# A change to a kernel

A Trainium2 kernel in raw Bass. Each change is traced through the code before it is run; then its result is given, and at the end why.

## The inputs

From the reference program:

~~~python
kernel_name = 'mk_recurrent_d4_jaxref_r8_e2b9bb'
~~~

The reference program's inputs, by name, type and shape:

~~~text
L0_attn_x: float32 [8, 256, 128]
L0_attn_qk_w: float32 [128, 256]
L0_attn_qk_b: float32 [256]
L0_attn_lepe_w: float32 [3, 128, 128]
L0_attn_lepe_b: float32 [128]
L0_ffn_in_proj_w: float32 [384, 128]
L0_ffn_in_proj_b: float32 [384]
L0_ffn_out_w: float32 [128, 128]
L0_ffn_out_b: float32 [128]
L0_ffn_ln1_g: float32 [128]
L0_ffn_ln1_b: float32 [128]
L0_ffn_router_w: float32 [8, 128]
L0_ffn_router_b: float32 [8]
L0_ffn_w1: float32 [8, 128, 128]
L0_ffn_b1: float32 [8, 128]
L0_ffn_w2: float32 [8, 128, 128]
L0_ffn_b2: float32 [8, 128]
L0_ffn_ln2_g: float32 [128]
L0_ffn_ln2_b: float32 [128]
L1_attn_ln_scale: float32 [128]
L1_attn_ln_bias: float32 [128]
L1_attn_W_hidden: float32 [128, 512]
L1_attn_b_hidden: float32 [512]
L1_attn_W_qk: float32 [128, 128]
L1_attn_b_qk: float32 [128]
L1_attn_os_weight: float32 [2, 128]
L1_attn_os_bias: float32 [2, 128]
L1_attn_W_out: float32 [256, 128]
L1_attn_b_out: float32 [128]
L1_ffn_Wr: float32 [128, 8]
L1_ffn_br: float32 [8]
L1_ffn_W1: float32 [8, 128, 512]
L1_ffn_b1: float32 [8, 512]
L1_ffn_W2: float32 [8, 512, 128]
L1_ffn_b2: float32 [8, 128]
L1_ffn_gamma: float32 [128]
L1_ffn_beta: float32 [128]
L1_ffn_token_mask: int32 [4, 256]
L2_attn_Wq: float32 [128, 128]
L2_attn_bq: float32 [128]
L2_attn_Wk: float32 [128, 128]
L2_attn_bk: float32 [128]
L2_attn_Wv: float32 [128, 128]
L2_attn_bv: float32 [128]
L2_ffn_wf: float32 [128, 128]
L2_ffn_uf: float32 [128, 128]
L2_ffn_bf: float32 [128]
L2_ffn_wi: float32 [128, 128]
L2_ffn_ui: float32 [128, 128]
L2_ffn_bi: float32 [128]
L2_ffn_wc: float32 [128, 128]
L2_ffn_uc: float32 [128, 128]
L2_ffn_bc: float32 [128]
L2_ffn_wo: float32 [128, 128]
L2_ffn_uo: float32 [128, 128]
L2_ffn_bo: float32 [128]
L2_ffn_in_c: float32 [128]
L3_attn_Wr: float32 [128, 2]
L3_attn_br: float32 [2]
L3_attn_step_bias: float32 [3]
L3_attn_ln1_g: float32 [128]
L3_attn_ln1_b: float32 [128]
L3_attn_ln2_g: float32 [128]
L3_attn_ln2_b: float32 [128]
L3_attn_ls1: float32 [128]
L3_attn_ls2: float32 [128]
L3_attn_Wqkv: float32 [128, 384]
L3_attn_Wout: float32 [128, 128]
L3_attn_Wgate: float32 [128, 128]
L3_attn_Win_ssm: float32 [128, 256]
L3_attn_conv_w: float32 [128, 1, 4]
L3_attn_conv_b: float32 [128]
L3_attn_Wout_ssm: float32 [128, 128]
L3_attn_Wg: float32 [128, 8]
L3_attn_W1: float32 [8, 128, 256]
L3_attn_W2: float32 [8, 256, 128]
L3_attn_W3: float32 [8, 128, 256]
L3_ffn_norm_scale: float32 [128]
L3_ffn_gate_w: float32 [128, 8]
L3_ffn_gate_b: float32 [8]
L3_ffn_mlp1_w: float32 [8, 128, 512]
L3_ffn_mlp1_b: float32 [8, 512]
L3_ffn_mlp2_w: float32 [8, 256, 128]
L3_ffn_mlp2_b: float32 [8, 128]
~~~

## The kernel

This version passes the check below. Parts that the changes do not touch are left out, as marked.

~~~python
import numpy as np
import concourse.bass as bass
from concourse import mybir
from concourse.alu_op_type import AluOpType as ALU
F32 = mybir.dt.float32
BF16 = mybir.dt.bfloat16
I32 = mybir.dt.int32
ACT = mybir.ActivationFunctionType
AX = mybir.AxisListType.X
P = 128
C = 128
NB, NS = 8, 256
NT = NB * NS // P
TOK = NB * NS
# ... lines 15 to 18 left out
TILES = 40
NOWHERE = 65536.0
class Mark:
    def __init__(self, total, sem, step):
        self.total, self.sem, self.step = total, sem, step
        self.base = total[0]
    def up(self):
        self.total[0] += 1
        return self.sem, self.step
    def at(self, k):
        return self.sem, (self.base + k + 1) * self.step
    def now(self):
        return self.sem, self.total[0] * self.step
# ... lines 32 to 40 left out
    for _ in range(idle):
# ... lines 42 to 47 left out
def grow(ap, n):
    return ap.unsqueeze(1).broadcast_to((ap.shape[0], n, ap.shape[1]))
def grow_in(ap, n):
    return ap.unsqueeze(2).broadcast_to((ap.shape[0], ap.shape[1], n))
class Pack:
    def __init__(self, fields):
        self.at, n = {}, 0
        for name, width in fields:
            self.at[name] = (n, n + width)
            n += width
        self.width = n
    def on(self, tensor, start=0):
# ... lines 60 to 72 left out
W1 = [("hidden", 512), ("qk", 128), ("out", 256), ("router", 8), ("ln_g", 1), ("ln_b", 1), ("qk_b", 1),
      ("osw", 2), ("osb", 2), ("gate_b", 2), ("gamma", 1), ("beta", 1), ("b1", 32), ("w1", 4096), ("w2", 4096)]
R1 = [("hidden_b", 512), ("out_b", 128), ("router_b", 8), ("b2", 1024)]
W2 = [("wq", 128), ("wk", 128), ("wv", 128), ("wf", 128), ("wi", 128), ("wc", 128), ("uf", 128), ("ui", 128),
# ... lines 77 to 85 stand in the diff
    "square0_gate_mm square0_v_mm square0_qk_mm square0_scores square0_av square0_out_mm "
# ... lines 87 to 114 left out
class Net:
    def __init__(self, nc, ins, out):
        self.nc, self.ins, self.out, self.signals, self.same = nc, ins, out, {}, {}
# ... lines 118 to 121 left out
        sb = self.sbuf
        self.x = sb("x", [P, NT, C])
        self.xn = sb("xn", [P, NT, C])
        self.xT = sb("xT", [P, NB, NS + 2])
        self.s = sb("s", [P, NT, C])
        self.g = sb("g", [P, NT, C])
        self.t1_ids = sb("t1", [P, NT, C + 1])
        self.t1 = self.t1_ids[:, :, 0:C]
        self.tT = sb("tT", [P, TOK])
        self.work = sb("work", [P, 10496])
        self.c = Pack(CONSTS).on(sb("consts", [P, Pack(CONSTS).width]))
        w0, r0, w1, r1, w2, r2, w3, r3 = (Pack(f) for f in (W0, R0, W1, R1, W2, R2, W3, R3))
# ... lines 134 to 137 left out
        self.w3, self.r3 = w3.on(wts, 0), r3.on(wts, w3.width)
        w2s = sb("weights2", [P, w2.width + r2.width])
        self.w2, self.r2 = w2.on(w2s, 0), r2.on(w2s, w2.width)
        a = w3.width + r3.width
        self.beyond = wts[:, a:a + TOK + NT]
        self.stats = sb("stats", [P, NT, 6])
# ... lines 144 to 151 left out
        self.ei = sb("ei", [P, E], I32)
        self.vi = sb("vi", [P, NT], I32)
        self.digits = sb("digits", [P, 8], I32)
        self.tie = sb("tie", [P, NT, E])
# ... lines 156 to 161 stand in the diff
        dt = nc.dram_tensor
        tiles = (24, 1, 40, 40)
        self.xs = [dt(f"xs{n}", (t * P, C + (n != 1)), F32, kind="Internal").ap() for n, t in enumerate(tiles)]
        self.ys = [dt(f"ys{n}", (t * P, C), F32, kind="Internal").ap() for n, t in enumerate((16, 32, 32, 32))]
        self.rows = dt("rows", (TOK, C), F32, kind="Internal").ap()
        self.parts = [dt(f"{n}_parts", (3 * 8, NB, 16 * NS), BF16, kind="Internal").ap() for n in "qk"]
        self.D, self.A, self.G = self.sig("dve_step"), self.sig("act_step"), self.sig("pool_step")
    def sbuf(self, name, shape, dt=F32):
        return self.nc.alloc_sbuf_tensor(name, shape, dt)
    def sig(self, name, step=1):
        name = self.same.get(name, name)
        if name not in self.signals:
            self.signals[name] = ([0], self.nc.alloc_semaphore(f'{len(self.signals)}_{name}'))
        return Mark(*self.signals[name], step)
    def bank(self, i, n=512):
        return self.banks[:, i * 512:i * 512 + n]
# ... lines 178 to 185 left out
class Stage:
    def __init__(self, n):
        self.n, self.c, nc = n, n.c, n.nc
        self.tensor, self.vector, self.scalar, self.gpsimd, self.sync = nc.tensor, nc.vector, nc.scalar, nc.gpsimd, nc.sync
        self.D, self.A, self.G = n.D, n.A, n.G
        self.setup()
    def setup(self):
        pass
# ... lines 194 to 199 left out
    def pool(self):
        yield
    def sp(self):
        yield
class Later:
    def __init__(self, stage, idle):
        self.stage, self.idle = stage, idle
# ... lines 207 to 212 left out
    def pool(self):
        return self.stage.pool()
    def sp(self):
        return later(self.stage.sp(), self.idle)
class Start(Stage):
    def setup(self):
        n = self.n
        n.x_in = [n.sig(f"x_in{q}", 16) for q in range(4)]
        n.c_in, n.zeroed, n.edge = n.sig("consts_in", 16), n.sig("zeroed"), n.sig("edge")
        n.w_in = {w: n.sig(f"{w}_in", 16) for w in ("w0", "r0", "w1", "r1", "w2", "r2", "w3", "r3")}
        n.cleared = [n.sig(f"cleared{i}", 16) for i in range(4)]
    def load(self, name, pack, rows=False):
# ... lines 225 to 227 left out
        n, sp = self.n, self.sync
# ... lines 229 to 235 left out
        for i, tiles in enumerate((24, 32, 40, 40)):
# ... lines 237 to 251 left out
class Load3(Start):
    def setup(self):
        pass
    def sp(self):
        n, sp = self.n, self.sync
        sp.wait_ge(*n.gate_made.at(3))
        self.load("w3", n.w3)
        self.load("r3", n.r3, True)
        yield
    def pool(self):
        yield
def rsqrt_steps(v, D, out, var, t, vi):
# ... lines 264 to 267 left out
    for _ in range(3):
# ... lines 269 to 271 left out
        v.scalar_tensor_tensor(out=t, in0=t, scalar=-0.5, in1=var, op0=ALU.mult, op1=ALU.mult).then_inc(*D.up())
# ... lines 273 to 278 stand in the diff
    def setup(self):
        n = self.n
        self.factors, self.rows_d, self.rows_a = n.sig("norm_factors"), n.sig("norm_rows_d"), n.sig("norm_rows_a")
        self.gained_d, self.gained_p = n.sig("norm_gained_d"), n.sig("norm_gained_p")
    def done(self, t):
        if self.gain is not None:
            return self.gained_d.at(0) if t < 11 else self.gained_p.at(0)
        return self.rows_a.at(t // 3) if t % 3 == 2 else self.rows_d.at(t - t // 3)
    def tile(self, t):
        for s in self.source(t):
            self.vector.wait_ge(*s)
# ... lines 290 to 296 stand in the diff
        v.wait_ge(*D.now())
        v.tensor_tensor(diff, st[:, :, 1], st[:, :, 4], ALU.subtract).then_inc(*D.up())
# ... lines 299 to 326 left out
    def act(self):
# ... lines 328 to 332 left out
        for t in range(2, NT, 3):
            a.activation(self.dst[:, t, :], self.src[:, t, :], ACT.Identity, bias=nmr[:, t:t + 1],
                         scale=rstd[:, t:t + 1]).then_inc(*self.rows_a.up())
            yield
    def pool(self):
        if self.gain is not None:
            g, G, d = self.gpsimd, self.G, self.dst[:, 11:NT, :]
# ... lines 340 to 342 left out
            g.wait_ge(*G.now())
            g.tensor_tensor(d, d, grow(self.bias, NT - 11), ALU.add).then_inc(*self.gained_p.up())
        yield
class Norms(Stage):
    def __init__(self, n, once, twice, source):
        self.once, self.twice, self.source = once, twice, source
        super().__init__(n)
    def setup(self):
        n = self.n
        self.factors, self.rows_d, self.rows_a = n.sig("norm_factors"), n.sig("norm_rows_d"), n.sig("norm_rows_a")
    def once_done(self, t):
        return self.rows_d.at(t)
    def twice_done(self, t):
# ... lines 356 to 363 stand in the diff
    def on_dve(self, dst, which, t):
        rstd, nmr = self.factor(which, t)
        self.vector.tensor_scalar(dst[:, t, :], self.n.x[:, t, :], rstd, nmr, ALU.mult, ALU.add).then_inc(*self.rows_d.up())
    def on_act(self, dst, which, t):
        rstd, nmr = self.factor(which, t)
        self.scalar.activation(dst[:, t, :], self.n.x[:, t, :], ACT.Identity, bias=nmr, scale=rstd).then_inc(*self.rows_a.up())
# ... lines 370 to 372 left out
        n, v, D, st = self.n, self.vector, self.D, self.n.stats
# ... lines 374 to 412 left out
    def __init__(self, n, src, dst, source, gain=None, bias=None, free=(), banks=(0, 1, 2, 3), pe_free=(), by_dve=(0, 2)):
        self.src, self.dst, self.source, self.gain, self.bias = src, dst, source, gain, bias
        self.by_dve = () if gain is not None else by_dve
        self.free, self.use_banks, self.pe_free = free, banks, pe_free
        super().__init__(n)
    def setup(self):
        n = self.n
        self.turned, self.out_d, self.out_a = n.sig("turned"), n.sig("turned_out_d"), n.sig("turned_out_a")
    def done(self, q):
        if q in self.by_dve:
            return self.out_d.at(self.by_dve.index(q))
        return self.out_a.at([p for p in range(4) if p not in self.by_dve].index(q))
# ... lines 425 to 463 left out
    def __init__(self, n, src, dst, plain, source, gain, bias, free):
        self.plain = plain
        super().__init__(n, src, dst, source, gain, bias, free)
# ... lines 467 to 487 left out
    def setup(self):
        n = self.n
        self.lg_mm, self.lg, self.top, self.asked, self.summed, self.placed, self.tiles, self.t_exp = (
            n.sig(f"route_{s}") for s in ("logits_mm", "logits", "top", "asked", "summed", "placed", "tiles", "exp"))
# ... lines 492 to 504 left out
        n, v, D = self.n, self.vector, self.D
# ... lines 506 to 526 left out
        n, v, D, t = self.n, self.vector, self.D, self.n.v[9][:, :]
# ... lines 528 to 547 left out
        n, v, D, ps = self.n, self.vector, self.D, self.n.bank(bank)
# ... lines 549 to 561 left out
        v, D, u = self.vector, self.D, self.n.k8[3][:, :, :]
# ... lines 563 to 566 left out
    def dve_slots(self, ohs, route, bank, pause=0):
        n, v, D = self.n, self.vector, self.D
        idx, gates, expert_of = n.routes[route]
# ... lines 570 to 572 left out
        at = n.k8[6][:, :, :]
        for _ in range(pause):
# ... lines 575 to 577 left out
        rounded, end, base = (n.e8[i][:, :] for i in range(3))
# ... lines 579 to 601 left out
    def __init__(self, n, name, rows, table, route, fan, sources, limit=None, second=None, ids=None, pace=None):
        self.ids, self.pace = ids, pace
        self.rows, self.table, self.route, self.fan, self.sources, self.limit = rows, table, route, fan, sources, limit
        self.second = second
        super().__init__(n)
        self.sent = n.sig(f"sent_{name}", 16)
    def done(self):
        return self.sent.at(NT * self.fan - 1)
# ... lines 610 to 631 left out
    def __init__(self, n, outs, table, sources, name):
        self.outs, self.table, self.sources = outs, table, sources
        super().__init__(n)
        self.got = [n.sig(f"back_{name}{q}", 16) for q in range(4)]
    def done(self, t):
        return self.got[t // 4].at(len(self.outs) - 1)
    def sp(self):
        sp = self.sync
# ... lines 640 to 648 left out
    def __init__(self, n, function):
        self.function = function
        super().__init__(n)
# ... lines 652 to 657 left out
    def __init__(self, n, source, gain, bias):
        self.source, self.gain, self.bias = source, gain, bias
        super().__init__(n)
    def setup(self):
        n = self.n
        self.turned, self.silu, self.back, self.made = (n.sig(f"gate_{s}") for s in ("turned", "silu", "back", "made"))
        n.gate_made = self.made
    def done(self, t):
        return self.made.at(t // 4)
# ... lines 667 to 686 left out
        n, v, D = self.n, self.vector, self.D
# ... lines 688 to 697 left out
class Gate(Stage):
    def __init__(self, n, sources):
        self.sources = sources
        super().__init__(n)
    def setup(self):
        n = self.n
        self.silu = n.sig("gate_silu")
        n.gate_d, n.gate_p = n.sig("gate_d"), n.sig("gate_p")
        self.made_d, self.made_p = n.gate_d, n.gate_p
    def done(self, t):
        return self.made_d.at(0) if t < 11 else self.made_p.at(0)
# ... lines 709 to 714 left out
    def dve(self):
        n, v, D, sl = self.n, self.vector, self.D, slice(0, 11)
# ... lines 717 to 719 left out
        v.tensor_tensor(n.x[:, sl, :], n.x[:, sl, :], n.g[:, sl, :], ALU.add).then_inc(*self.made_d.up())
        yield
    def pool(self):
        n, g, G, sl = self.n, self.gpsimd, self.G, slice(11, NT)
        g.wait_ge(*self.silu.at(0))
        g.tensor_tensor(n.g[:, sl, :], n.g[:, sl, :], n.s[:, sl, :], ALU.mult).then_inc(*G.up())
        g.wait_ge(*G.now())
# ... lines 727 to 743 stand in the diff
                                                    "product2", "y"))
        at = [0]
        def part(w):
# ... lines 747 to 764 stand in the diff
        if self.route is None:
# ... lines 766 to 773 left out
    def on_act(self, n):
        return self.NF == 2 or (self.NF == 4 and n % 2 == 1)
    def rows_in(self, n):
        a, u = self.scalar, n % 4
# ... lines 778 to 785 stand in the diff
        bank, tb, mb, yb = self.n.bank, self.turn_banks, self.mid_bank, self.y_banks
# ... lines 787 to 789 left out
        def turn(n):
            if n < N:
                if n >= len(tb):
                    pe.wait_ge(*self.xT.at(n - len(tb)))
# ... lines 794 to 823 left out
    def act(self):
        a, N, NF = self.scalar, self.TILES, self.NF
# ... lines 826 to 829 left out
        def turned(n):
            if n < N:
# ... lines 832 to 841 stand in the diff
            a.wait_ge(*self.A.now())
        a.activation(self.n.scrap[:, :], self.n.scrap[:, :], self.BUSY).then_inc(*self.A.up())
        for n in range(N + 4):
            if 0 <= n - 2 < N:
                self.act_end(n - 2)
            if 0 <= n - 3 < N and self.on_act(n - 3):
# ... lines 848 to 851 left out
                a.activation(self.at_[m % 4][:, 0:128 * NF], self.n.bank(self.mid_bank + m % 4, 128 * NF),
                             ACT.Copy).then_inc(*self.aT_a.up())
# ... lines 854 to 858 left out
    def dve(self):
        v, N, NF = self.vector, self.TILES, self.NF
# ... lines 861 to 863 left out
        for n in range(N + 4):
# ... lines 865 to 868 left out
            if 0 <= n - 3 < N and not self.on_act(n - 3):
# ... lines 870 to 872 left out
                v.wait_ge(*self.a_turned.at(m))
# ... lines 874 to 884 stand in the diff
                self.dve_mid(n, off.get(n))
# ... lines 886 to 904 stand in the diff
        pass
# ... lines 906 to 908 left out
        pass
# ... lines 910 to 916 stand in the diff
    def dve_mid(self, n, off):
        v, u, F = self.vector, n % 4, self.F
# ... lines 919 to 923 left out
    def act_mid(self, n):
        a, u, F = self.scalar, n % 4, self.F
# ... lines 926 to 928 left out
        a.activation(self.ha[u][:, 0:F], self.hm[u][:, 0:F], ACT.Gelu).then_inc(*self.a.up())
# ... lines 930 to 932 left out
class FullExperts(Stage):
    CAP = 320
    def __init__(self, n, table, sources, mapped, rows):
        self.table, self.sources, self.mapped, self.map = table, sources, mapped, rows
        super().__init__(n)
    def setup(self):
        n = self.n
        self.row_in = [n.sig(f"full_in{e}", 16) for e in range(E)]
        self.back = n.sig("full_back", 16)
        self.turned, self.xT, self.prod1, self.a, self.prod2, self.y = (
            n.sig(f"expert_{s}") for s in ("turned", "xT", "product1", "a", "product2", "y"))
        w, flat = n.work, [a[:, :, :].rearrange("p t c -> p (t c)") for a in (n.g, n.t1_ids)]
        self.rows = [flat[k // NT][:, k % NT * 128:k % NT * 128 + 128] for k in range(20)]
        self.yb = [w[:, 128 * k:128 * k + 128] for k in range(20)]
        self.hT = [w[:, 5632 + 640 * i:6272 + 640 * i] for i in range(2)]
        self.hid = [w[:, 6912 + 1280 * i:8192 + 1280 * i].rearrange("p (f n) -> p f n", f=4) for i in range(2)]
    def done(self):
        return [self.back.at(19)]
    @staticmethod
    def tiles(e):
        first = 5 * (e // 2) + 3 * (e % 2)
        return range(first, first + 3 - e % 2)
    def answers(self, e):
        at = 0
# ... lines 957 to 1058 left out
        t1, g = (a[:, :, :].rearrange("p t c -> p (t c)") for a in (n.t1_ids, n.g))
        self.prods = [w[:, 8192:9216], t1[:, 0:1024], g[:, 0:1024], w[:, 9216:10240], t1[:, 1024:2048], g[:, 1024:2048]]
        self.mx, self.sm = w[:, 10240:10368], w[:, 10368:10496]
    def done(self, q):
        return self.ctx.at(q)
# ... lines 1064 to 1067 left out
        before = sum(self.pooled(i) for i in range(k))
# ... lines 1069 to 1081 left out
        n, pe, c, wq, bank = self.n, self.tensor, self.c, self.n.w0["qkv"], self.n.bank
        pe.wait_ge(*n.w_in["w0"].at(0))
        for i, (part, j) in enumerate(self.PROJ):
# ... lines 1085 to 1127 left out
        n, v, D = self.n, self.vector, self.D
        v.wait_ge(*n.w_in["w0"].at(0))
        for i, (part, j) in enumerate(self.PROJ):
# ... lines 1131 to 1159 left out
        for i, (part, j) in enumerate(self.PROJ):
# ... lines 1161 to 1190 left out
    def __init__(self, n, source):
        self.source = source
        super().__init__(n)
# ... lines 1194 to 1197 left out
        at = [3600]
        def part(w):
            at[0] += w
            return n.work[:, at[0] - w:at[0]]
# ... lines 1202 to 1212 left out
        n, pe, bank = self.n, self.tensor, self.n.bank
# ... lines 1214 to 1266 left out
        n, v, D, c = self.n, self.vector, self.D, self.c
        two = lambda a: a.rearrange("p (b n) -> p b n", n=NS)
# ... lines 1269 to 1301 left out
                v.tensor_tensor(self.mz[:, 2 * j:2 * j + 2, :], grow(c["heads"], 2), grow_in(self.km[:, 2 * j:2 * j + 2], 8),
                                ALU.mult).then_inc(*self.kv.up())
        yield
class LocalConv(Stage):
    def __init__(self, n, out):
        self.out = out
        super().__init__(n)
    def setup(self):
        n = self.n
        self.mm, self.s, self.biased = n.sig("conv_mm"), n.sig("conv_rows"), n.sig("conv_biased")
    def done(self, j):
        return self.biased.at(j)
# ... lines 1314 to 1338 left out
    def __init__(self, n, features, conv):
        self.f, self.conv = features, conv
        super().__init__(n)
    def setup(self):
        n = self.n
        self.out_mm, self.s, self.freed = n.sig("linear_out_mm"), n.sig("linear_rows"), n.sig("linear_freed")
        self.zz = n.work[:, 9824:9856].rearrange("p (r h) -> p r h", h=8)
        self.o = n.work[:, 9856:10368]
    def done(self):
        return self.s.at(3)
# ... lines 1349 to 1362 left out
        n, v, D = self.n, self.vector, self.D
        heads = lambda a: a.rearrange("p (r h e) -> p r h e", r=4, e=16)
        rows = lambda a: a.rearrange("p (r c) -> p r c", c=C)
# ... lines 1366 to 1378 left out
    def __init__(self, n, heads):
        self.heads = heads
        super().__init__(n)
    def setup(self):
        n = self.n
        self.mm, self.added = n.sig("mha_out_mm"), n.sig("mha_out_added")
# ... lines 1385 to 1400 left out
    def __init__(self, n, free):
        self.turn, self.free = n.turn, free
        super().__init__(n)
# ... lines 1404 to 1409 left out
        n, v, D = self.n, self.vector, self.D
# ... lines 1411 to 1425 left out
        n, v, D = self.n, self.vector, self.D
# ... lines 1427 to 1434 left out
    n.turn = Turn(n, n.xn, lambda q: n.xT[:, 2 * q:2 * q + 2, 1:1 + NS], n.norm0.done, free=[n.edge.at(0)], pe_free=[n.c_in.at(0)])
    n.run(n.turn)
    heads = HeadsAttention(n)
    n.run(heads)
    out = HeadsOut(n, heads)
    norm = Norm(n, n.t1, n.t1, lambda t: [out.added.at(t)], n.r0["ln1_g"], n.r0["ln1_b"])
    n.run(out, norm)
    conv = LocalConv(n, out)
    n.run(conv)
    n.turn = Turn(n, n.t1, lambda q: n.tT[:, q * 512:(q + 1) * 512], norm.done, free=[out.mm.at(NT - 1)])
# ... lines 1445 to 1447 left out
    sent = Dispatch(n, "0", n.t1_ids, n.xs[0], 0, 1, [n.cleared[0].at(0), route.placed.at(0)], ids=n.t1_ids[:, :, C])
    features = LinearFeatures(n, route.asked.at(0))
    n.run(sent, features)
    experts = GeluExperts(n, n.xs[0], n.ys[0], [sent.done(), route.tiles.at(0), features.kv.at(3)], n.w0["w1"], n.w0["w2"], n.r0["b1"], n.r0["b2"], 0, 128)
    experts.turn_banks, experts.y_banks, experts.mid_bank = (2,), (7,), 3
# ... lines 1453 to 1463 left out
    def __init__(self, n, lane, batches, late):
        self.lane, self.batches, self.late = lane, batches, late
        super().__init__(n)
# ... lines 1467 to 1476 left out
    def done(self):
        return self.rows.at(len(self.batches) - 1)
# ... lines 1479 to 1572 left out
class RowMap(Stage):
    TILES = TOK * 5 // 4 // P
    def __init__(self, n, placed):
        self.placed = placed
        super().__init__(n)
    def setup(self):
# ... lines 1579 to 1586 left out
        N = self.TILES
# ... lines 1588 to 1793 left out
    def __init__(self, n, sources):
        self.sources = sources
        super().__init__(n)
        self.kept = n.sig("rows_kept", 16)
    def sp(self):
        n, sp = self.n, self.sync
        for s in self.sources:
            sp.wait_ge(*s)
        sp.dma_start(n.rows.rearrange("(t p) c -> p t c", p=P), n.xn[:, :, :]).then_inc(*self.kept.up())
        yield
# ... lines 1804 to 1844 left out
    def __init__(self, n, lane, batches):
        self.lane, self.batches = lane, batches
        super().__init__(n)
# ... lines 1848 to 1856 left out
    def done(self):
        return self.rows.at(len(self.batches) - 1)
# ... lines 1859 to 1940 left out
    def setup(self):
        self.mm, self.n.rotated = self.n.sig("rotary_weights_mm"), self.n.sig("rotary_weights")
# ... lines 1943 to 2053 left out
class HeadSpace(Stage):
    ROWS, FILLED = 96, 48
# ... lines 2056 to 2266 left out
    def sp(self):
        for _ in range(2):
            yield
        for half in range(2):
            self.n.heads.sp_maxima(0, half)
            yield
class ConvWeights(Stage):
    def setup(self):
        n = self.n
        self.made = n.sig("gates3_edge")
        self.taps = [n.xn[:, m, :] for m in range(4)]
        self.gate_w = n.e8[3][:, :]
    def pool(self):
        n, g = self.n, self.gpsimd
        g.wait_ge(*n.w_in["w3"].at(0))
        g.wait_ge(*n.w_in["r3"].at(0))
        for q in range(4):
            g.wait_ge(*n.turn.done(q))
# ... lines 2285 to 2290 stand in the diff
        n = self.n
        (self.lg_mm, self.lg, self.alpha, self.h, self.told, self.x_mm, self.sg, self.gated, self.z_mm, self.z,
         self.xc, self.out_mm, self.rows, self.g_mm, self.g) = (n.sig(f"gates3_{s}") for s in (
             "logits_mm", "logits", "alpha", "halt", "halt_weight", "x_mm", "sigmoid", "conv", "z_mm", "z", "product",
# ... lines 2295 to 2299 left out
    def pe(self):
        n, pe, w3, bank = self.n, self.tensor, self.n.w3, self.n.bank
# ... lines 2302 to 2310 left out
        for j in range(4):
# ... lines 2312 to 2321 left out
            pe.matmul(bank(2), w3["ssm"][:, 128:256], X, start=True, stop=True).then_inc(*self.z_mm.up())
# ... lines 2323 to 2328 stand in the diff
            pe.wait_ge(*self.z.at(j))
            for q in range(4):
                ins = pe.matmul(bank(2)[:, q * 128:(q + 1) * 128], tile(4 * j + q), w3["gate"], start=True, stop=True)
            ins.then_inc(*self.g_mm.up())
            yield
    def act(self):
        n, a, r3 = self.n, self.scalar, self.n.r3
        h = n.v[14][:, :]
        rows = lambda x: x.rearrange("p (r c) -> p r c", c=C)
# ... lines 2338 to 2343 stand in the diff
                a.wait_ge(*self.told.at(0))
                a.activation(h, self.hl[:, :, 1], ACT.Sigmoid, bias=r3["step_b"][:, 1:2]).then_inc(*self.h.up())
# ... lines 2346 to 2348 left out
            a.activation(self.sgb, n.bank(1), ACT.Sigmoid, bias=n.w3["conv_b"]).then_inc(*self.sg.up())
            a.wait_ge(*self.z_mm.at(j))
            a.activation(self.zb, n.bank(2), ACT.Sigmoid).then_inc(*self.z.up())
            yield
            yield
            if j == 0:
                a.wait_ge(*n.ffn_route.lg.at(0))
            a.wait_ge(*self.out_mm.at(j))
            a.activation(n.s[:, 4 * j:4 * j + 4, :], rows(n.bank(1)), ACT.Copy).then_inc(*self.rows.up())
            a.wait_ge(*self.g_mm.at(j))
            a.activation(n.g[:, 4 * j:4 * j + 4, :], rows(n.bank(2)), ACT.Sigmoid).then_inc(*self.g.up())
            yield
    def dve(self):
        n, v, D, w3, r3 = self.n, self.vector, self.D, self.n.w3, self.n.r3
        rem, wsum, h = n.v[13][:, :], n.wsum, n.v[14][:, :]
        v.wait_ge(*n.w_in["r3"].at(0))
        v.wait_ge(*self.lg_mm.at(0))
        v.tensor_tensor(self.hl, n.bank(3, NT * 2).rearrange("p (t n) -> p t n", n=2), grow(r3["halt_b"], NT), ALU.add).then_inc(*self.lg.up())
# ... lines 2367 to 2434 left out
class HeadsSoftmax(Stage):
    def setup(self):
        self.h = self.n.heads
# ... lines 2438 to 2499 left out
    def dve(self):
# ... lines 2501 to 2504 left out
        for s in range(128 + 9):
# ... lines 2506 to 2525 left out
            if m >= 0 and m % 16 == 15:
                mb = m // 16
# ... lines 2528 to 2533 stand in the diff
        for s in self.free:
            a.wait_ge(*s)
        a.wait_ge(*self.A.now())
        a.activation(n.scrap[:, :], n.scrap[:, :], ACT.Exp).then_inc(*self.A.up())
        for s in range(128 + 9):
            if s < 128:
# ... lines 2540 to 2542 left out
                a.activation(h.PT[s % 8], bank(2 + s % 3), ACT.Exp, scale=float(np.float32(8.0) ** np.float32(-0.5))).then_inc(*h.exp.up())
            m = s - 2
            if m >= 0 and m % 8 == 7 and m < 128:
# ... lines 2546 to 2549 left out
                a.activation(h.oTb[half], bank(6 + half), ACT.Copy).then_inc(*h.oT.up())
            m = s - 6
            if m >= 0 and m % 16 == 15:
# ... lines 2553 to 2555 left out
                a.activation(h.otTb, bank(5, 256), ACT.Copy).then_inc(*h.otT.up())
# ... lines 2557 to 2559 left out
    def pool(self):
        n, g, G, h = self.n, self.gpsimd, self.G, self.h
# ... lines 2562 to 2576 stand in the diff
            sp.wait_ge(*s)
        for s in range(128):
# ... lines 2579 to 2581 left out
            if s % 8 == 7 and s < 96:
                b, half = s // 16 + 2, s % 16 // 8
                sp.wait_ge(*h.pass2.at(s))
                for u in (b // 2 * 2, b // 2 * 2 + 1):
                    sp.wait_ge(*h.put_done(u))
# ... lines 2587 to 2619 stand in the diff
        self.less, self.p2, self.exps = (self.n.sig(f"route3_{s}") for s in ("less", "p2", "exps"))
# ... lines 2621 to 2633 left out
    def dve(self):
        n, v, D = self.n, self.vector, self.D
        lg, gates = n.k8[0][:, :, :], n.routes[0][1]
# ... lines 2637 to 2654 left out
        v.tensor_tensor(gates[:, 0, :], Z, sm, ALU.mult).then_inc(*D.up())
# ... lines 2656 to 2662 stand in the diff
        n = self.n
        self.gain = n.w3["norm"]
        self.sum, self.glu, self.lin = n.sig("ffn_sum"), n.sig("ffn_glu"), n.sig("ffn_lin")
    def dve_mid(self, n, off):
# ... lines 2667 to 2671 left out
        v.tensor_tensor(hm, self.n.bank(2 + u), self.n.r3["mlp1_b"][:, bass.ds(off * 4, 512)], ALU.add).then_inc(*self.sum.up())
        v.wait_ge(*self.sum.at(n))
        v.tensor_scalar(hm[:, 0:256], hm[:, 0:256], 7.0, None, ALU.min).then_inc(*self.glu.up())
        v.tensor_scalar(hm[:, 256:512], hm[:, 256:512], 7.0, -7.0, ALU.min, ALU.max).then_inc(*self.lin.up())
    def act_mid(self, n):
# ... lines 2677 to 2680 left out
        a.activation(self.ha[u][:, 256:512], self.hm[u][:, 0:256], ACT.Silu, scale=self.ALPHA).then_inc(*self.mid.up())
# ... lines 2682 to 2689 left out
    def dve_out(self, n, off):
# ... lines 2691 to 2698 stand in the diff
            a.wait_ge(*self.a.at(n - 4))
        a.wait_ge(*self.prod1.at(n))
        a.activation(self.hm[u][:, 0:256], self.n.bank(2 + u, 256), ACT.Silu).then_inc(*self.mid.up())
# ... lines 2702 to 2707 left out
    def dve_out(self, n, off):
        self.vector.tensor_copy(self.answer(n), self.n.bank(6 + n % 2, 128)).then_inc(*self.y.up())
class FfnGate(Stage):
    def __init__(self, n, rows, got, idle):
        self.rows, self.got, self.idle = rows, got, idle
        super().__init__(n)
    def setup(self):
        n = self.n
        self.ffn, self.silu = n.sig("end_ffn"), n.sig("end_silu")
    def dve(self):
        n, v, D = self.n, self.vector, self.D
        gates = n.routes[1][1]
# ... lines 2720 to 2759 left out
    def __init__(self, n, rows, got):
        self.rows, self.got = rows, got
        super().__init__(n)
    def setup(self):
        n = self.n
        self.first, self.made = n.sig("end_first"), n.sig("end_rows")
        self.stored = n.sig("stored", 16)
# ... lines 2767 to 2793 left out
def layer3(n, before):
    norms = Norms(n, None, n.beyond.rearrange("p (t c) -> p t c", c=C + 1)[:, :, 0:C], lambda t: [before.done(t)])
    n.run(norms)
    route, parts, gates = RouteFfn(n), HeadParts(n), Gates3(n)
# ... lines 2798 to 2800 left out
    n.run(parts, route, Later(gates, 3), Later(FirstMaxima(n), 7))
    softmax = HeadsSoftmax(n)
    sent3 = Dispatch(n, "3", route.rows_ids, n.xs[3], 1, 2, [n.cleared[3].at(0), route.placed.at(1)], ids=route.rows_ids[:, :, C],
# ... lines 2804 to 2816 stand in the diff
    sent2 = Dispatch(n, "2", n.t1_ids, n.xs[2], 0, 2, [n.cleared[2].at(0), mix.placed.at(1)], ids=n.t1_ids[:, :, C])
    n.run(sent2)
    ffn = FfnExperts(n, n.xs[3], n.ys[3], [sent3.done(), mix.placed.at(1)], n.w3["mlp1"], n.w3["mlp2"], 1)
    n.run(ffn)
    xt = n.xT[:, :, :].rearrange("p b n -> p (b n)")[:, 0:NT * C]
# ... lines 2822 to 2828 stand in the diff
    got = Back(n, rows, n.ys[2], experts.done(), "mix")
    n.run(got)
    n.run(Ending(n, rows, got))
def build(nc, ins, out):
    n = Net(nc, ins, out.rearrange("(t p) c -> p t c", p=P))
    before = layer0(n)
    before = layer1(n, before)
    n.run(Load3(n))
    before = layer2(n, before)
# ... lines 2838 to 2870 left out
def packed(fields, values):
    return np.ascontiguousarray(np.concatenate([np.asarray(values[n], np.float32).reshape(-1, w) for n, w in fields], axis=1))
def lay_out(a):
    T = np.transpose
# ... lines 2875 to 2877 left out
    A, B = g("L0_attn_"), g("L0_ffn_")
# ... lines 2879 to 2889 left out
    A, B = g("L1_attn_"), g("L1_ffn_")
# ... lines 2891 to 2896 left out
    A, B = g("L2_attn_"), g("L2_ffn_")
# ... lines 2898 to 2903 left out
    A, B = g("L3_attn_"), g("L3_ffn_")
    qkv = A("Wqkv")
    w13 = np.stack([T(A("W1"), (1, 0, 2)), T(A("W3"), (1, 0, 2))], axis=2).reshape(C, 4096)
    halves = np.r_[0:512:2, 1:512:2]
    o["w3"] = packed(W3, {
# ... lines 2909 to 2919 stand in the diff
def kernel(**inputs):
    import concourse.bacc as bacc
    from concourse.bass_utils import run_bass_kernel_spmd
# ... lines 2923 to 2929 left out
~~~

## The check

Each version is built for the chip and then run in the instruction-level simulator with its race detector on. The run must end, and the outputs must be finite and agree with the reference within bounds. A version can fail by a data race, a semaphore race, a deadlock, NaN or inf, wrong values, a read of memory that it has not written, or a refusal by the build. The simulator fills memory that was never written with NaN and refuses most reads of bytes that still belong to an earlier tile. The race detector takes semaphore waits and drains, with what follows from them, as order. Queue order serves between TensorE's matmuls and transposes, except in the row-tile case below; on another engine it does not order a compute instruction's write after an earlier compute instruction's read, whatever the distance. It also counts as data races, when nothing orders them, two engines on one PSUM bank and 32-partition quadrant, reads included; two matmuls from different row tiles of one tiling mode into one bank and quadrant; and two Pool instructions in which different Q7 cores both read or both write the same 16 partitions, the cores being counted from each operand's start partition. A wait on an engine's compute instruction covers its earlier compute instructions. Most reads of SBUF or PSUM bytes last written under another tensor's name are refused, padding included.

## Change 1, to the kernel above

~~~diff
--- before.py
+++ after.py
@@ -77,9 +77,9 @@
       ("uc", 128), ("wo", 128), ("uo", 128), ("bq", 1), ("bk", 1), ("bf", 1), ("bi", 1), ("bc", 1), ("c0", 1)]
 R2 = [("bv", 128), ("bo", 128)]
 W3 = [("q", 128), ("k", 128), ("v", 128), ("gate", 128), ("ssm", 256), ("ssm_out", 128), ("attn_out", 128),
-      ("halt", 2), ("router", 8), ("gate_w", 8), ("ln_g", 1), ("ln_b", 1), ("norm", 1), ("conv_b", 1),
+      ("halt", 2), ("router", 8), ("gate_w", 8), ("ln_g", 1), ("ln_b", 1), ("norm", 1), ("conv_b", 1), ("ln2_g", 1), ("ln2_b", 1),
       ("w13", 4096), ("w2", 2048), ("mlp1", 4096), ("mlp2", 2048)]
-R3 = [("ln2_g", 128), ("ln2_b", 128), ("ls1", 128), ("ls2", 128), ("halt_b", 2), ("step_b", 3), ("conv_w", 512),
+R3 = [("ls1", 128), ("ls2", 128), ("halt_b", 2), ("step_b", 3), ("conv_w", 512),
       ("gate_b", 8), ("mlp1_b", 4096), ("mlp2_b", 1024)]
 SAME_PE = (
     "mha_projected mha_v_mm mha_used linear_qk linear_swapped linear_k_turned linear_kv_mm linear_out_mm mha_out_mm conv_mm",
@@ -156,6 +156,7 @@
         self.chosen = sb("chosen", [P, NT, E])
         self.zero = sb("zero", [P, C + 1])
         self.bf16_ones = sb("bf16_ones", [P, 128])[:, :]
+        self.keep = sb("keep", [P, NT])
         self.back_to = sb("back_to", [P, 2 * TILES], I32)
         self.norm_factor = sb("norm_factor", [P, 4, NT])
         self.banks = nc.alloc_psum_tensor("banks", [P, 8 * 512], F32)
@@ -273,6 +274,7 @@
         v.wait_ge(*D.now())
         v.scalar_tensor_tensor(out=out, in0=t, scalar=1.5, in1=out, op0=ALU.add, op1=ALU.mult).then_inc(*D.up())
 class Norm(Stage):
+    tiles = range(NT)
     def __init__(self, n, src, dst, source, gain=None, bias=None, free=()):
         self.src, self.dst, self.source, self.gain, self.bias, self.free = src, dst, source, gain, bias, free
         super().__init__(n)
@@ -290,7 +292,7 @@
     def dve(self):
         n, v, D, st = self.n, self.vector, self.D, self.n.stats
         diff, both, q, var, rstd, nmr = (n.v[i][:, :] for i in range(6))
-        for t in range(NT):
+        for t in self.tiles:
             self.tile(t)
             v.bn_stats(st[:, t, :], self.src[:, t, :]).then_inc(*D.up())
             yield
@@ -356,8 +358,8 @@
         if self.once is not None:
             return self.rows_a.at(t)
         return self.rows_a.at(t // 3) if t % 3 == 2 else self.rows_d.at(t - t // 3)
-    def late_done(self):
-        return self.rows_a.at(NT // 3 + NT - 1)
+    def late_done(self, t):
+        return self.rows_a.at(NT // 3 + t)
     def factor(self, which, t):
         f = self.n.norm_factor
         return f[:, which, t:t + 1], f[:, 2 + which, t:t + 1]
@@ -727,17 +729,17 @@
         g.tensor_tensor(n.x[:, sl, :], n.x[:, sl, :], n.g[:, sl, :], ALU.add).then_inc(*self.made_p.up())
         yield
 class Experts(Stage):
-    F, NF, TILES = 128, 1, 24
+    F, NF, TILES = 128, 1, 23
     BUSY = ACT.Gelu
     turn_banks, mid_bank, y_banks = (0, 1), 2, (6, 7)
     def __init__(self, n, xs, ys, sources, weights1, weights2, route=None, before=None):
         self.xs, self.ys, self.sources, self.w1, self.w2, self.route, self.before = xs, ys, sources, weights1, weights2, route, before
         super().__init__(n)
-    RETURNS, gain = 0, 1.0
+    RETURNS, gain, bias = 8, 1.0, 0.0
     def setup(self):
         n = self.n
         self.row_in = [n.sig(f"expert_in{u}", 16) for u in range(4)]
-        self.row_out = [n.sig(f"expert_{'back' if self.RETURNS else 'out'}{u}", 16) for u in range(self.RETURNS // 4 or 4)]
+        self.row_out = [n.sig(f"expert_back{u}", 16) for u in range(self.RETURNS // 4)]
         self.to = n.sig("expert_to")
         (self.turned, self.xT, self.prod1, self.mid, self.a, self.a_turned, self.aT_d, self.aT_a, self.prod2,
          self.y) = (n.sig(f"expert_{s}") for s in ("turned", "xT", "product1", "middle", "a", "a_turned", "aT_d", "aT_a",
@@ -747,18 +749,17 @@
             at[0] += w
             return n.work[:, at[0] - w:at[0]]
         self.rows, self.hT, self.hm, self.ha, self.at_ = ([part(w) for _ in range(4)]
-                                                          for w in (C + (self.RETURNS > 0), C, self.F, self.F, self.F))
-        self.yb = [part(C) for _ in range(self.RETURNS or 4)]
-        self.first = self.before.first + self.TILES if self.before else 0
+                                                          for w in (C + 1, C, self.F, self.F, self.F))
+        self.yb = [part(C) for _ in range(self.RETURNS)]
+        self.groups = -(-self.TILES // 4)
+        self.first = self.before.first + 4 * self.before.groups if self.before else 0
     def done(self):
-        if self.RETURNS:
-            return [self.returned(g) for g in range(self.TILES // 4 - self.RETURNS // 4, self.TILES // 4)]
-        return [self.row_out[u].at((self.TILES - 1 - u) // 4) for u in range(4)]
+        last = self.first // 4 + self.groups
+        return [self.returned(g) for g in range(last - len(self.row_out), last)]
     def returned(self, g):
-        if g < 0:
-            return self.before.returned(self.before.TILES // 4 + g)
-        every = self.RETURNS // 4
-        return self.row_out[(self.first // 4 + g) % every].at(4 * (g // every) + 3)
+        every = len(self.row_out)
+        return self.row_out[g % every].at(sum(4 if (k + 1) % self.groups else self.TILES - 4 * self.groups + 4
+                                              for k in range(g % every, g + 1, every)) - 1)
     def answer(self, n):
         return self.yb[(self.first + n) % len(self.yb)]
     def offset(self, eng, n):
@@ -778,8 +779,7 @@
         if n < self.TILES:
             if n >= 4:
                 a.wait_ge(*self.turned.at(n - 4))
-                if self.RETURNS:
-                    a.wait_ge(*self.to.at(n - 4))
+                a.wait_ge(*self.to.at(n - 4))
             a.dma_start(self.rows[u], self.xs[n * P:(n + 1) * P, :]).then_inc(*self.row_in[u].up())
     def pe(self):
         pe, N, NF, F = self.tensor, self.TILES, self.NF, self.F
@@ -832,10 +832,10 @@
                 if n >= 4:
                     a.wait_ge(*self.prod1.at(n - 4))
                 a.wait_ge(*self.turned.at(n))
-                a.activation(self.hT[n % 4], self.n.bank(self.turn_banks[n % len(self.turn_banks)], 128), ACT.Copy, scale=self.gain).then_inc(*self.xT.up())
-                if self.RETURNS:
-                    k = (self.first + n) % (2 * TILES)
-                    a.activation(self.n.back_to[:, k:k + 1], self.rows[n % 4][:, C:C + 1], ACT.Copy).then_inc(*self.to.up())
+                a.activation(self.hT[n % 4], self.n.bank(self.turn_banks[n % len(self.turn_banks)], 128), ACT.Identity, scale=self.gain,
+                             bias=self.bias).then_inc(*self.xT.up())
+                k = (self.first + n) % (2 * TILES)
+                a.activation(self.n.back_to[:, k:k + 1], self.rows[n % 4][:, C:C + 1], ACT.Copy).then_inc(*self.to.up())
         turned(0)
         self.rows_in(4)
         if self.A.total[0]:
@@ -874,11 +874,8 @@
                 v.tensor_copy(self.at_[m % 4][:, 0:128 * NF], self.n.bank(self.mid_bank + m % 4, 128 * NF)).then_inc(*self.aT_d.up())
             if n - 4 >= 0:
                 m = n - 4
-                if self.RETURNS:
-                    if m % 4 == 0 and self.first + m >= self.RETURNS:
-                        v.wait_ge(*self.returned((m - self.RETURNS) // 4))
-                elif m >= 4:
-                    v.wait_ge(*self.row_out[m % 4].at(m // 4 - 1))
+                if m % 4 == 0 and self.first + m >= self.RETURNS:
+                    v.wait_ge(*self.returned((self.first + m - self.RETURNS) // 4))
                 v.wait_ge(*self.prod2.at(m))
                 self.dve_out(m, off.get(m))
             if n < N:
@@ -886,19 +883,13 @@
             yield
     def pool(self):
         g = self.gpsimd
-        for n in range(self.TILES if self.RETURNS else 0):
+        for n in range(self.TILES):
             k = (self.first + n) % (2 * TILES)
             g.wait_ge(*self.to.at(n))
             g.wait_ge(*self.y.at(n))
             g.indirect_dma_start(self.ys[:, :], bass.IndirectOffsetOnAxis(ap=self.n.back_to[:, k:k + 1], axis=0), self.answer(n), None,
                                  bounds_check=self.ys.shape[0] - 1, oob_is_err=False).then_inc(
                                      *self.row_out[(self.first + n) // 4 % (self.RETURNS // 4)].up())
-            yield
-    def sp(self):
-        sp = self.sync
-        for n in range(0 if self.RETURNS else self.TILES):
-            sp.wait_ge(*self.y.at(n))
-            sp.dma_start(self.ys[n * P:(n + 1) * P, :], self.answer(n)).then_inc(*self.row_out[n % 4].up())
             yield
     biased = True
     def act_end(self, n):
@@ -910,7 +901,6 @@
     def dve_mid(self, n, off):
         pass
 class GeluExperts(Experts):
-    RETURNS = 8
     def __init__(self, n, xs, ys, sources, weights1, weights2, b1, b2, route, width):
         self.b1, self.b2, self.F, self.NF = b1, b2, width, width // 128
         super().__init__(n, xs, ys, sources, weights1, weights2, route)
@@ -2285,6 +2275,8 @@
         for m in range(4):
             g.tensor_tensor(self.taps[m], n.w3["ssm"][:, 0:128], n.r3["conv_w"][:, 128 * m:128 * m + 128], ALU.mult).then_inc(*self.made.up())
         g.tensor_scalar(self.gate_w, n.w3["gate_w"], n.w3["norm"], None, ALU.mult).then_inc(*self.made.up())
+        for w in ("ssm_out", "attn_out"):
+            g.tensor_tensor(n.w3[w], n.w3[w], n.r3["ls1"], ALU.mult).then_inc(*self.made.up())
         yield
 class Gates3(Stage):
     def setup(self):
@@ -2323,6 +2315,7 @@
             yield
             yield
             pe.wait_ge(*self.xc.at(j))
+            pe.wait_ge(*n.conv.made.at(6))
             for q in range(4):
                 ins = pe.matmul(bank(1)[:, q * 128:(q + 1) * 128], self.xcb[:, q * 128:(q + 1) * 128], w3["ssm_out"], start=True, stop=True)
             ins.then_inc(*self.out_mm.up())
@@ -2338,6 +2331,7 @@
         yield
         a.wait_ge(*self.lg.at(0))
         a.activation(n.alpha, self.hl[:, :, 0], ACT.Sigmoid).then_inc(*self.alpha.up())
+        a.activation(n.keep[:, :], self.hl[:, :, 0], ACT.Sigmoid, scale=-1.0).then_inc(*self.alpha.up())
         a.activation(h, self.hl[:, :, 1], ACT.Sigmoid, bias=r3["step_b"][:, 0:1]).then_inc(*self.h.up())
         for j in range(4):
             if j == 1:
@@ -2528,6 +2522,9 @@
                 v.wait_ge(*h.vals.at(mb))
                 v.wait_ge(*h.out_mm.at(mb))
                 v.tensor_copy(n.t1[:, 2 * mb:2 * mb + 2, :], bank(5, 256).rearrange("p (r c) -> p r c", r=2)).then_inc(*h.out.up())
+            m = s - 48
+            if m >= 0 and m % 8 == 4 and m < 80:
+                self.blend.early(m // 8)
             yield
     def act(self):
         n, a, h, bank = self.n, self.scalar, self.h, self.n.bank
@@ -2562,15 +2559,28 @@
         for s in self.free:
             g.wait_ge(*s)
         g.wait_ge(*G.now())
-        send = self.sent.pool()
-        for b in range(NB):
+        send, blend = self.sent.pool(), self.blend
+        def some(k):
+            for _ in range(k):
+                next(send, None)
+        def values(b):
             if b >= 2:
-                for _ in range(5):
-                    next(send)
                 g.wait_ge(*h.pv.at(4 * (b - 2) + 3))
             g.tensor_copy(h.Vs[b % 2][:, :, :, 0:8], n.t1[:, 2 * b:2 * b + 2, :].rearrange("p r (h x) -> p r h x", h=16)).then_inc(*h.vals.up())
-            yield
-        yield from send
+        values(0)
+        values(1)
+        for w in range(8):
+            some(1)
+            if w >= 2:
+                blend.rows(g, w - 2, blend.gated, blend.made)
+            some(1)
+            blend.base(2 * w)
+            some(3)
+            blend.base(2 * w + 1)
+            if w < 6:
+                values(w + 2)
+        blend.rows(g, 6, blend.gated, blend.made)
+        yield
     def sp(self):
         h, sp = self.h, self.sync
         for s in self.free:
@@ -2587,33 +2597,39 @@
                 h.load(b, half)
             yield
 class Blend(Stage):
+    def __init__(self, n, norms, gates):
+        self.norms, self.gates = norms, gates
+        super().__init__(n)
     def setup(self):
         n = self.n
-        self.made_d, self.made_p = n.sig("blend_d"), n.sig("blend_p")
+        self.based, self.gated, self.made, self.gated_d, self.made_d = (
+            n.sig(f"blend_{s}") for s in ("based", "gated", "made", "gated_d", "d"))
     def done(self, t):
-        return self.made_d.at(0) if t < 11 else self.made_p.at(0)
-    def some(self, e, steps, made, a, b):
-        n = self.n
-        s_, t_ = n.s[:, a:b, :], n.t1[:, a:b, :]
-        e.wait_ge(*n.heads.out.at(7))
-        e.wait_ge(*self.norms.late_done())
-        e.tensor_tensor(t_, t_, n.g[:, a:b, :], ALU.mult).then_inc(*steps.up())
-        e.wait_ge(*steps.now())
-        e.tensor_tensor(t_, t_, s_, ALU.subtract).then_inc(*steps.up())
-        e.wait_ge(*steps.now())
-        e.tensor_tensor(t_, t_, grow_in(n.alpha[:, a:b], C), ALU.mult).then_inc(*steps.up())
-        e.wait_ge(*steps.now())
-        e.tensor_tensor(s_, s_, t_, ALU.add).then_inc(*steps.up())
-        e.wait_ge(*steps.now())
-        e.tensor_tensor(s_, s_, grow(n.r3["ls1"], b - a), ALU.mult).then_inc(*steps.up())
-        e.wait_ge(*steps.now())
-        e.tensor_tensor(s_, s_, n.xn[:, a:b, :], ALU.add).then_inc(*made.up())
+        return self.made.at(t) if t < 14 else self.made_d.at(t - 14)
+    def base(self, t):
+        n, g = self.n, self.gpsimd
+        g.wait_ge(*self.norms.late_done(t))
+        g.wait_ge(*self.gates.alpha.at(1))
+        g.scalar_tensor_tensor(out=n.s[:, t, :], in0=n.s[:, t, :], scalar=n.keep[:, t:t + 1], in1=n.xn[:, t, :], op0=ALU.mult,
+                               op1=ALU.add).then_inc(*self.based.up())
+    def rows(self, e, b, gated, made):
+        n, two = self.n, slice(2 * b, 2 * b + 2)
+        e.wait_ge(*n.heads.out.at(b))
+        e.wait_ge(*self.based.at(2 * b + 1))
+        e.tensor_tensor(n.t1[:, two, :], n.t1[:, two, :], n.g[:, two, :], ALU.mult).then_inc(*gated.up())
+        e.wait_ge(*gated.now())
+        for t in (2 * b, 2 * b + 1):
+            e.scalar_tensor_tensor(out=n.s[:, t, :], in0=n.t1[:, t, :], scalar=n.alpha[:, t:t + 1], in1=n.s[:, t, :], op0=ALU.mult,
+                                   op1=ALU.add).then_inc(*made.up())
+    def early(self, t):
+        n, v = self.n, self.vector
+        v.wait_ge(*self.done(t))
+        v.bn_stats(n.stats[:, t, :], n.s[:, t, :]).then_inc(*self.D.up())
     def dve(self):
-        self.some(self.vector, self.D, self.made_d, 0, 11)
-        yield
-    def pool(self):
-        self.some(self.gpsimd, self.G, self.made_p, 11, NT)
-        yield
+        self.rows(self.vector, 7, self.gated_d, self.made_d)
+        yield
+class BlendNorm(Norm):
+    tiles = range(10, NT)
 class Route3(Router):
     def setup(self):
         super().setup()
@@ -2656,7 +2672,7 @@
         v.tensor_tensor(gates[:, 1, :], p2, sm, ALU.mult).then_inc(*D.up())
         yield from self.dve_slots([n.k8[1], n.k8[2]], 0, 6)
 class FfnExperts(Experts):
-    F, NF, TILES, BUSY, RETURNS = 512, 2, 40, ACT.Silu, 24
+    F, NF, TILES, BUSY, RETURNS = 512, 2, 39, ACT.Silu, 24
     ALPHA = 1.702
     def setup(self):
         super().setup()
@@ -2691,8 +2707,11 @@
         self.vector.scalar_tensor_tensor(out=self.answer(n), in0=self.n.bank(6 + n % 2, 128), scalar=1.0 / self.ALPHA,
                                          in1=self.n.r3["mlp2_b"][:, bass.ds(off, 128)], op0=ALU.mult, op1=ALU.add).then_inc(*self.y.up())
 class SiluExperts(Experts):
-    F, NF, TILES, BUSY, RETURNS = 512, 2, 40, ACT.Silu, 24
+    F, NF, TILES, BUSY, RETURNS = 512, 2, 39, ACT.Silu, 24
     biased = False
+    def setup(self):
+        super().setup()
+        self.gain, self.bias = self.n.w3["ln2_g"], self.n.w3["ln2_b"]
     def act_mid(self, n):
         a, u = self.scalar, n % 4
         if n >= 4:
@@ -2804,13 +2823,13 @@
                      pace=softmax.pace)
     softmax.sent, softmax.norms = sent3, norms
     softmax.free = [gates.rows.at(3), gates.g.at(3), parts.values.at(3), parts.low.at(7), n.heads.mp.at(1)] + [n.heads.put_done(u) for u in (5, 6, 7)]
+    blend = Blend(n, norms, gates)
+    softmax.blend = blend
     n.run(softmax)
-    blend = Blend(n)
-    blend.norms = norms
     n.run(blend)
-    norm = Norm(n, n.s, n.t1, lambda t: [blend.done(t)], n.r3["ln2_g"], n.r3["ln2_b"])
+    norm = BlendNorm(n, n.s, n.t1, lambda t: [blend.done(t)])
     n.run(norm)
-    n.turn = Turn(n, n.t1, lambda q: n.tT[:, q * 512:(q + 1) * 512], norm.done)
+    n.turn = Turn(n, n.t1, lambda q: n.tT[:, q * 512:(q + 1) * 512], norm.done, n.w3["ln2_g"], n.w3["ln2_b"])
     n.run(n.turn)
     mix = Route3(n)
     n.run(mix)
@@ -2822,7 +2841,7 @@
     ffn_rows = [a.rearrange("p (t c) -> p t c", c=C) for a in (xt, n.tT[:, :])]
     ffn_got = Back(n, ffn_rows, n.ys[3], ffn.done(), "ffn")
     n.run(ffn_got)
-    experts = SiluExperts(n, n.xs[2], n.ys[2], [sent2.done(), mix.tiles.at(0), ffn.y.at(39)], n.w3["w13"], n.w3["w2"], 0, ffn)
+    experts = SiluExperts(n, n.xs[2], n.ys[2], [sent2.done(), mix.tiles.at(0), ffn.y.at(38)], n.w3["w13"], n.w3["w2"], 0, ffn)
     gate = FfnGate(n, ffn_rows, ffn_got, 10)
     n.run(experts, gate)
     rows = [n.work[:, i * 2048:(i + 1) * 2048].rearrange("p (t c) -> p t c", c=C) for i in range(2)]
@@ -2909,11 +2928,11 @@
         "q": qkv[:, 0:C], "k": qkv[:, C:2 * C], "v": qkv[:, 2 * C:], "gate": A("Wgate"),
         "ssm": A("Win_ssm"), "ssm_out": A("Wout_ssm"), "attn_out": A("Wout"), "halt": A("Wr"), "router": A("Wg"),
         "gate_w": B("gate_w"), "ln_g": A("ln1_g")[:, None], "ln_b": A("ln1_b")[:, None],
-        "norm": B("norm_scale")[:, None], "conv_b": A("conv_b")[:, None], "w13": w13,
+        "norm": B("norm_scale")[:, None], "ln2_g": A("ln2_g")[:, None], "ln2_b": A("ln2_b")[:, None], "conv_b": A("conv_b")[:, None], "w13": w13,
         "w2": T(A("W2").reshape(E, 2, C, C), (2, 0, 1, 3)).reshape(C, 2048),
         "mlp1": T(B("mlp1_w")[:, :, halves], (1, 0, 2)).reshape(C, 4096),
         "mlp2": T(B("mlp2_w").reshape(E, 2, C, C), (2, 0, 1, 3)).reshape(C, 2048)})
-    o["r3"] = packed(R3, {"ln2_g": A("ln2_g"), "ln2_b": A("ln2_b"), "ls1": A("ls1"), "ls2": A("ls2"),
+    o["r3"] = packed(R3, {"ls1": A("ls1"), "ls2": A("ls2"),
                           "halt_b": A("br"), "step_b": A("step_bias"), "conv_w": A("conv_w").reshape(C, 4).T, "gate_b": B("gate_b"),
                           "mlp1_b": B("mlp1_b")[:, halves], "mlp2_b": B("mlp2_b")})
     return o
~~~

### Trace

1. Hunks in order.
- W3 gains `ln2_g`, `ln2_b` (1 wide each); R3 loses two 128-wide rows. `lay_out` is changed to match.
- New SBUF tensor `keep` [P, 16].
- `Norm.tiles`; `BlendNorm` runs bn_stats only for tiles 10 to 15.
- `late_done(t)` is per tile on `rows_a`.
- `Experts`: TILES 24 to 23, RETURNS always 8 or more, new `groups`, `first`, `done` and `returned`. The hT copy becomes Identity with bias, the `to` copy is unconditional, and `sp` is removed.
- The DVE wait in `Experts.dve` uses a global group index.
- `ConvWeights` scales `ssm_out` and `attn_out` by ls1. `Gates3.pe` waits `n.conv.made.at(6)`. ACT writes `keep`.
- `HeadsSoftmax`: DVE calls `blend.early`, Pool interleaves dispatch, values, base and rows.
- `Blend` is rewritten; Ffn and Silu TILES become 39; Silu gets gain and bias; layer3 wiring changes.

2. Weights. Does packing stay consistent? W3 and R3 name the same keys as the two dictionaries. `ln2_g` at [:, None] is one column, and `Turn` receives it like a per-partition gain. Total width falls by 254, so `beyond` starts lower in `wts`, inside the tensor. `keep` costs 64 bytes per partition before padding, while its neighbours are unchanged. These close.

3. Tile counts. Top-1: 2048 rows over 8 experts need at most 16 + 7 = 23 tiles. Top-2: 4096 rows need at most 32 + 7 = 39. `xs` still holds 24 and 40 tiles, so indices n*P stay in bounds. `ffn.y.at(38)` is the last of 39. Closed.

4. `keep`: ACT writes sigmoid(-x), which is 1 - alpha, as the second `alpha.up()`. `base` waits `self.gates.alpha.at(1)` before reading it, which also covers the earlier ACT write of `n.alpha`. Algebra: old (s + alpha(tg - s))ls1 + xn. New: s*keep + xn, then + t*g*alpha, with ls1 moved into both projection weights. The sums agree. `Gates3.pe` waits for made 6, and the made order is taps 0 to 3, gate_w 4, ssm_out 5, attn_out 6, so both weights are scaled. Closed by `pe.wait_ge(*n.conv.made.at(6))` as far as the `ssm_out` read is printed; the reader of `attn_out` is left out.

5. Blend order. `rows(b)` waits `heads.out.at(b)` and `based.at(2b+1)`. At w = 2, `rows(0)` needs based 1, and base(0), base(1) were issued at w = 0. At w = 7, `rows(5)` needs based 11, issued at w = 5. After the loop `rows(6)` needs 13, present. DVE `rows(7)` needs 15, issued at w = 7. Each Pool read of an earlier Pool result has a wait: `gated.now()` for t1 and based for s. `early(9)` at s = 48 + 76 = 124 needs made 9, from `rows(4)` at w = 6, behind values(7), which waits pv 23, from batch 5. That lies before s = 124. No cycle appears in the printed waits. The tail norm waits `self.tile(t)` for 10 to 15; stats 0 to 9 come from `early` on the same DVE under D. Closed.

6. `Experts` return semaphores, single stage. Gelu: RETURNS 8, every = 2, groups = 6, the last group of 3. Sem 0 takes groups 0, 2, 4: 12 increments; sem 1 takes 1, 3, 5: 4 + 4 + 3 = 11. `done`: last = 6, so `returned(4)` = at(11) and `returned(5)` = at(10). Both are reached. At m = 8 the wait is `returned(0)` = at(3), the first four answers. Good.

7. FfnExperts: first = 0, every = 6, groups = 10. Its increments are sem 0: groups 0, 6 = 8; sem 1: 8; sem 2: 8; sem 3: groups 3, 9 = 4 + 3 = 7; sem 4: 4; sem 5: 4. For sem 3, `returned(9)` sums 4 + 3 and gives at(6), the seventh. Good. Bases left from layer 0 are absorbed because `Mark.base` is taken at creation.

8. SiluExperts with `before` = ffn: first = 0 + 4 * 10 = 40. What base do its marks have? `setup` runs `self.row_out = [n.sig(f"expert_back{u}", 16) ...]`, and `sig` returns a fresh `Mark` with `self.base = total[0]`. The object is built after `n.run(ffn)`. The body of `run` is left out. Could emission be deferred, leaving the base without ffn's increments? The passing code answers: its Silu used `at(4 * (g // every) + 3)` with local g, and every later stage reuses names such as `expert_y` with index 0 meaning its own first. Both need totals that already include the earlier stage. Moreover `if self.A.total[0]` reads totals during emission. So the base includes ffn: sem 4 has base B4 + 4, where B4 is whatever preceded ffn.

9. First trip of Silu DVE with an output: m = 0. `m % 4 == 0 and self.first + m >= self.RETURNS` is 40 >= 24, true. It waits `self.returned((40 + 0 - 24) // 4)` = returned(4). That is `row_out[4].at(sum over k in range(4, 5, 6) - 1)` = at(3), value (B4 + 4 + 3 + 1) * 16 = (B4 + 8) * 16. The bytes it protects were sent by ffn's group 4, which brings the semaphore only to (B4 + 4) * 16. The removed branch `if g < 0: return self.before.returned(...)` was what used the earlier base; now ffn's groups are counted in the sum and in the base.

10. Who can supply the missing four? Pool increments `row_out[(40 + n) // 4 % 6]`: for n = 0 to 3 that is 10 % 6 = 4. Those scatters follow `g.wait_ge(*self.y.at(n))`. `y.at(0)` is raised by `self.dve_out(m, ...)`, which stands after the very wait on the same DVE queue. DVE waits for Pool's scatters of tiles 0 to 3, Pool waits for y 0: a cycle on every schedule.

11. Does the end agree? `done`: last = 10 + 10 = 20, `returned(14)` on sem 2 sums k = 2, 8, 14: 12 above a base already 8 past ffn's start. Silu adds only group 14 there, 4 increments. That value is never reached either.

12. Other places. hT with `ACT.Identity`, scale and bias both [P, 1] or both immediate, fits what the Trainium skill's ScalarE page gives for ACTIVATE. Pool `scalar_tensor_tensor` works on SBUF operands only, never PSUM; the Trainium skill does not say more about that instruction on Pool. The removed `sp` in Experts had no user, as all stages now have RETURNS of 8 or more.

13. Weighing: the cycle in steps 9 and 10 is certain and needs no data or timing. Step 5 and the Pool instruction leave only small doubts about an earlier failure. The forecast is a hang in the layer 3 SiluExperts stage, with DVE held at its first output tile on `expert_back4`.

Verdict before the run: it deadlocks (chance of passing: 4 in 100).

### Result

The version was refused by the build.

~~~text
ValueError: I-8907: Engine Pool is invalid for TensorScalarPtr instruction. Must be DVE. A scalar_tensor_tensor runs only on the Vector engine (DVE), and the compiler refuses the program. Use nc.vector.scalar_tensor_tensor
  line 185, in run: weave(*[s.pool() for s in stages])
  line 37, in weave: next(lane)
  line 2577, in pool: blend.base(2 * w)
  line 2613, in base: g.scalar_tensor_tensor(out=n.s[:, t, :], in0=n.s[:, t, :], scalar=n.keep[:, t:t + 1], in1=n.xn[:, t, :], op0=ALU.mult,
~~~

## Trying a fix

The build refuses I-8907, a `TensorScalarPtr` on Pool; `scalar_tensor_tensor` runs only on DVE. `HeadsSoftmax.pool` calls `blend.base(2 * w)` at line 2577, and line 2613 issues the change's new `g.scalar_tensor_tensor`. `Blend.rows` hides the same slip in `e.scalar_tensor_tensor` when `e` is `g`. Step 12 accepted the instruction. Pool needs a product, a completion wait, then an add. Moving both to DVE would give up the Pool interleaving.

Steps 8 to 10 hold too: `SiluExperts` creates its marks after ffn, while `returned(4)` again counts ffn's four sends. It needs (B4 + 8) * 16, but only (B4 + 4) * 16 can precede its first `y`. Global group numbers require ffn's original marks. Sharing `row_out` supplies that base for DVE waits and `done`, and keeps the change's group arithmetic.

~~~diff
--- before.py
+++ after.py
@@ -740,5 +740,5 @@
         n = self.n
         self.row_in = [n.sig(f"expert_in{u}", 16) for u in range(4)]
-        self.row_out = [n.sig(f"expert_back{u}", 16) for u in range(self.RETURNS // 4)]
+        self.row_out = self.before.row_out if self.before else [n.sig(f"expert_back{u}", 16) for u in range(self.RETURNS // 4)]
         self.to = n.sig("expert_to")
         (self.turned, self.xT, self.prod1, self.mid, self.a, self.a_turned, self.aT_d, self.aT_a, self.prod2,
@@ -2611,6 +2611,7 @@
         g.wait_ge(*self.norms.late_done(t))
         g.wait_ge(*self.gates.alpha.at(1))
-        g.scalar_tensor_tensor(out=n.s[:, t, :], in0=n.s[:, t, :], scalar=n.keep[:, t:t + 1], in1=n.xn[:, t, :], op0=ALU.mult,
-                               op1=ALU.add).then_inc(*self.based.up())
+        g.tensor_scalar(n.s[:, t, :], n.s[:, t, :], n.keep[:, t:t + 1], None, ALU.mult).then_inc(*self.G.up())
+        g.wait_ge(*self.G.now())
+        g.tensor_tensor(n.s[:, t, :], n.s[:, t, :], n.xn[:, t, :], ALU.add).then_inc(*self.based.up())
     def rows(self, e, b, gated, made):
         n, two = self.n, slice(2 * b, 2 * b + 2)
@@ -2619,7 +2620,8 @@
         e.tensor_tensor(n.t1[:, two, :], n.t1[:, two, :], n.g[:, two, :], ALU.mult).then_inc(*gated.up())
         e.wait_ge(*gated.now())
+        e.tensor_tensor(n.t1[:, two, :], n.t1[:, two, :], grow_in(n.alpha[:, two], C), ALU.mult).then_inc(*gated.up())
+        e.wait_ge(*gated.now())
         for t in (2 * b, 2 * b + 1):
-            e.scalar_tensor_tensor(out=n.s[:, t, :], in0=n.t1[:, t, :], scalar=n.alpha[:, t:t + 1], in1=n.s[:, t, :], op0=ALU.mult,
-                                   op1=ALU.add).then_inc(*made.up())
+            e.tensor_tensor(n.s[:, t, :], n.s[:, t, :], n.t1[:, t, :], ALU.add).then_inc(*made.up())
     def early(self, t):
         n, v = self.n, self.vector
~~~

Both Pool expressions become forms already used there, with a wait between product and add. `based` still rises once per tile and `made` twice per batch, so later indices hold. Shared marks make returned(4) require only ffn's fourth group; returned(9) counts seven increments and returned(14) twelve. The split product gives `gated` a second increment per batch. Left-out ACT ordering, weight readers and slot lifetimes may still hide a race or deadlock, so passing is moderately likely. Chance of passing: 66 in 100.

The patched version passed the check.

The pass confirms that Pool accepts both replacement forms and that the patched schedule ends. The patch cures the fault for the check; it was not run on a chip. It gives up the fused form, also for DVE's batch 7 in the shared `rows`, where DVE could have kept it. The forecast's "ffn's fourth group" is group number 4, the fifth. No run tested the shared `row_out` alone, so that hunk is not proven.

## Why change 1 failed

The message gives the deciding rule: a `scalar_tensor_tensor` runs only on the Vector engine, whatever memory its operands use. Before the change, `some` served both engines with `tensor_tensor` alone.

For the return semaphores, a mark's base and its index have to count from the same point. The old local index began after ffn, and a negative group went to `self.before`. By the code, the unshared base with global sums is a separate fault, which the refusal hid and no run showed.

On a chip. The build refuses this version, so no program exists and nothing reaches a chip.

The trace in hindsight. Step 12 went wrong. It let the Pool instruction through with "Pool `scalar_tensor_tensor` works on SBUF operands only" and took a legal memory as a legal engine. Step 13 reduced it to a small doubt. The diff showed the contrast: the replaced `some` had used only `tensor_tensor` on either engine. That called for a check, though the rule itself comes from the message. Step 5 traced waits through the same calls without asking whether the engine takes them. Step 12 also says that the hT copy has scale and bias "both [P, 1] or both immediate". That is false for `FfnExperts`, which sets `self.gain = self.n.w3["norm"]` and inherits the immediate `bias` of 0.0; the mixed form did no harm in the run that passed.

Steps 8 to 11 hold by the printed code as that second fault. The patched version shares `row_out` and passed, which fits them, but no run had the unshared base with legal Pool instructions. Even so, a refusal of the build is met before any hang, so the forecast deadlock could not be first.

To carry over. When a change moves a fused operation such as `scalar_tensor_tensor` onto `gpsimd`, check that the engine accepts that instruction as well as its operands' memory, before tracing any waits.
